# A change to a kernel

A Trainium2 kernel in Tile. Each change is traced through the code before it is run; then its result is given, and at the end why.

## The inputs

From the reference program:

~~~python
kernel_name = 'mk_flamingo_gated_d1_seqx_r8_f94d82'
~~~

The reference program's inputs, by name, type and shape:

~~~text
x: float32 [64, 128, 128]
ctx_1024: float32 [64, 77, 128]
g_xattn: float32 [1]
g_ffn: float32 [1]
L0_xattn_Wk: float32 [128, 128]
L0_xattn_Wq: float32 [128, 128]
L0_xattn_Wv: float32 [128, 128]
L0_ffn_sim_matrix: float32 [128, 16]
L0_ffn_gates: float32 [16]
L0_ffn_q_proj: float32 [16, 128, 128]
L0_ffn_k_proj: float32 [16, 128, 128]
L0_ffn_v_proj: float32 [16, 128, 128]
L0_ffn_o_proj: float32 [16, 128, 128]
~~~

## The kernel

This version passes the check below. Parts that the changes do not touch are left out, as marked.

~~~python
import math
import numpy as np
from contextlib import ExitStack
import concourse.bass as bass
import concourse.tile as tile
from concourse import mybir
from concourse.masks import make_identity
from concourse._compat import with_exitstack
F32 = mybir.dt.float32
BF16 = mybir.dt.bfloat16
I32 = mybir.dt.int32
AF = mybir.ActivationFunctionType
ALU = mybir.AluOpType
AX = mybir.AxisListType
LN_EPS = 1e-5
NORM_EPS = 1e-12
@with_exitstack
def gated_xattn_moe_kernel(
    ctx: ExitStack,
    tc: tile.TileContext,
    x: bass.AP,
    cx: bass.AP,
# ... lines 23 to 34 left out
):
    nc = tc.nc
    B, T, C = x.shape
    S = cx.shape[1]
    E = sim.shape[1]
    P = 128
    assert T == P and C == P and S <= P
    G = 4
    NG = B // G
    NT = G * T
    RB = 8
    assert RB * E == P
    PAIRS = [
        tuple(int(e, 16) for e in pair)
# ... lines 49 to 56 left out
    NPAIR = len(PAIRS)
    NTILE = B * T // P
    NFIX = 2 * NTILE
    NMORE = 104
    HALF = NTILE // 2
    SPARE = HALF - 1
    def grown(k):
        if k == 0:
            return 0, 0
        spread = 6 + 0.3 * k
        return max(0, math.ceil(1.44 * k - spread)), math.floor(1.44 * k + spread)
    def tiles_at(j):
        at = [t for t in range(HALF) if grown(t)[0] <= j < grown(t + 1)[1]]
        for k in range(HALF, 0, -1):
            if NMORE - grown(k)[1] <= j < NMORE - grown(k - 1)[0]:
                at.append(NTILE - k)
        if grown(HALF)[0] <= j < NMORE - grown(HALF)[0]:
            at.append(SPARE)
        return min(at), max(at)
    assert sorted(PAIRS) == [(a, b) for a in range(E) for b in range(a + 1, E)]
    NI = 256
    LIFT = 1024.0
    assert LIFT > G * T
    NOFF = 5
    NB = 16
    assert NFIX + NMORE <= NI and NFIX == P
    ROW = C + E
    SROW = ROW + 8
    SCALE = 1.0 / math.sqrt(C)
    LATER = mybir.DependencyInfo(mybir.DependencyClass.NoSync, mybir.DependencyReason.DATA)
    FP16 = mybir.dt.float16
    SYNC = mybir.DependencyInfo(mybir.DependencyClass.Sync, mybir.DependencyReason.DATA)
    IN_RANGE = "made on the chip from counts that add up to the number of tokens"
    const = ctx.enter_context(tc.tile_pool(name="const", bufs=1))
    dram = ctx.enter_context(tc.tile_pool(name="dram", bufs=1, space=bass.MemoryType.DRAM))
    xrow = dram.tile([B * T, ROW], F32, tag="xrow", name="xrow")
    qkvrow = dram.tile([B * T, 3 * C], F32, tag="qkvrow", name="qkvrow")
    orow = dram.tile([B * T, C], F32, tag="orow", name="orow")
    ident = const.tile([P, P], F32, tag="ident", name="ident")
    make_identity(nc, ident)
    WST = 4 * C
    w_all = const.tile([P, E, WST], F32, tag="w_all", name="w_all")
    w_flat = w_all.rearrange("p e c -> p (e c)")
    SLOT = {"q": 0, "k": 1, "v": 2, "o": 3}
    def proj(n, e):
        return w_all[:, e, SLOT[n] * C : (SLOT[n] + 1) * C]
    tg_x = const.tile([P, 1], F32, tag="tg_x", name="tg_x")
    tg_f = const.tile([P, 1], F32, tag="tg_f", name="tg_f")
    std = const.tile([P, B], F32, tag="std", name="std")
    flag = const.tile([1, 1], I32, tag="flag", name="flag")
    def softmax(small, psc, ex, n, scale=None, many=G, scaled=False):
        nm = small.tile([P, G], F32, tag="nm", name=f"nm_{n}")[:, :many]
        nc.vector.tensor_reduce(nm, psc, AX.X, ALU.max, negate=True)
# ... lines 110 to 113 left out
        sums = small.tile([P, G], F32, tag="sums", name=f"sums_{n}")[:, :many]
# ... lines 115 to 124 left out
    def transposed(bank, pool, src, rows, cols, tag, n, copy=None, many=G, later=None):
        pt = bank(f"pt_{tag}_{n}")
        for j in range(many):
            made = nc.tensor.transpose(
                pt[:cols, j * rows : (j + 1) * rows],
                src[:, j, :],
                ident[:rows, :rows],
            )
            if later is not None and j == 0:
                tc.add_manual_dep(made.ins, later.ins.name, LATER, reason="between stages")
        dst = pool.tile([cols, G * rows], F32, tag=tag, name=f"{tag}_{n}")
        (copy or nc.scalar.copy)(dst[:, : many * rows], pt[:cols, : many * rows])
        return dst
    def between(bank, n, old, kind):
        unused = bank("unused")
        for k in range(n):
            new = nc.tensor.matmul(unused[:, :P], ident, ident, start=True, stop=True)
            if k == 0:
                tc.add_manual_dep(new.ins, old.ins.name, kind, reason="between stages")
            else:
                tc.add_manual_dep(new.ins, done.ins.name, LATER, reason="between stages")
            done = new
        return done
    def by_batch(rows, b0, n, lo, hi):
        return rows[b0 * T : (b0 + n) * T, lo:hi].rearrange("(b t) c -> t b c", t=T)
    def in_steps(streams, at_once=1):
        running, step = [], 0
        while streams or running:
            for _ in range(at_once if step == 0 else 1):
                if streams:
                    running.append(streams.pop(0))
            for s in list(running):
                if next(s, "done") == "done":
                    running.remove(s)
            step += 1
    @with_exitstack
    def first_stage(ctx, keep, begun):
        con = ctx.enter_context(tc.tile_pool(name="con_a", bufs=1))
        io = ctx.enter_context(tc.tile_pool(name="io", bufs=8))
        rows = ctx.enter_context(tc.tile_pool(name="rows", bufs=5))
        work = ctx.enter_context(tc.tile_pool(name="work", bufs=3))
        small = ctx.enter_context(tc.tile_pool(name="small", bufs=6))
        route_p = ctx.enter_context(tc.tile_pool(name="route", bufs=2))
        ps = ctx.enter_context(tc.tile_pool(name="ps_a", bufs=8, space=bass.MemoryType.PSUM))
        def c(tag, shape, dtype=F32):
            return con.tile(shape, dtype, tag=tag, name=tag)
        def bank(name, dtype=F32):
            return ps.tile([P, 512 if dtype == F32 else 1024], dtype, tag="tmp", name=name)
        def iota(name, shape, pattern, base, mult, dtype=F32):
            raw = c(f"{name}_i", shape, I32)
            nc.gpsimd.iota(raw, pattern=pattern, base=base, channel_multiplier=mult)
            done = c(name, shape, dtype)
            nc.gpsimd.tensor_copy(done, raw)
            return done
        def load(g):
            xt = io.tile([P, G, ROW], F32, tag="xt", name=f"xt_{g}")
            nc.sync.dma_start(xt[:, :, 0:C], x[g * G : (g + 1) * G].rearrange("b t c -> t b c"))
            ct = io.tile([S, G, C], F32, tag="ct", bufs=4, name=f"ct_{g}")
            nc.sync.dma_start(ct, cx[g * G : (g + 1) * G].rearrange("b s c -> s b c"))
            return xt, ct
# ... lines 185 to 193 left out
        loaded = {g: load(g) for g in range(3)}
        mhalf = c("mhalf", [P, 2 * RB])
# ... lines 196 to 232 left out
        def routing_constants():
            rank = iota("rank", [P, E], [[-1, E]], E, 0)
            identb = c("identb", [P, P], BF16)
            nc.gpsimd.tensor_copy(identb, ident)
            onesb = c("onesb", [P, P], BF16)
            nc.gpsimd.memset(onesb, 1.0)
            below = keep.tile([P, P], F32, tag="below", name="below")
            nc.gpsimd.affine_select(
                below,
                ones,
                pattern=[[1, P]],
                compare_op=ALU.is_gt,
                fill=0.0,
                base=0,
                channel_multiplier=-1,
            )
            belowb = keep.tile([P, P], BF16, tag="belowb", name="belowb")
            nc.gpsimd.tensor_copy(belowb, below)
            made["below"] = below
            made["lifted"] = c("lifted", [P, P], BF16)
            nc.vector.scalar_tensor_tensor(
                made["lifted"], ident, LIFT, below, ALU.mult, ALU.add
            )
            return rank, identb, onesb, belowb
        def pair_constants():
            table = np.zeros((NPAIR, E), np.float32)
            for n, (a, b) in enumerate(PAIRS):
                table[n, [a, b]] = 1.0
            wide = np.zeros((RB, E, RB, NPAIR), np.float32)
            for j in range(RB):
                wide[j, :, j, :] = table.T
            tables = (table, wide.reshape(P, RB * NPAIR))
            member = keep.tile([NPAIR, E], BF16, tag="member", name="member")
            members = c("members", [P, RB, NPAIR], BF16)
            for to, rows in zip((member, members.rearrange("p b n -> p (b n)")), tables):
                held = nc.inline_tensor(rows.astype(mybir.dt.np(BF16)), name=f"pairs_{len(rows)}")
                nc.scalar.dma_start(to, held.ap())
            tiles = np.arange(NTILE)
            before_t = (tiles[:, None] < tiles).astype(np.float32)
            before_t[:, HALF:] = np.where(tiles[:, None] >= tiles[HALF:], -1.0, 0.0)
            sums_t = np.ones((NTILE, NTILE + 1), np.float32)
            sums_t[:, :HALF] = tiles[:, None] <= tiles[:HALF]
            sums_t[:, HALF:NTILE] = tiles[:, None] >= tiles[HALF:]
            table = np.zeros((P, 4), np.float32)
            for t in range(NTILE):
                table[[t, NTILE + t], 0] = t + 1
                table[[t, NTILE + t], 1] = NFIX - 2 - 3 * t + (0 if t < HALF else NFIX + NMORE)
                k = t + 1 if t < HALF else NTILE - t
                lo, hi = grown(k)
                table[t, 2:] = -2 * k - (lo + hi) / 2, ((hi - lo) / 2 + 0.25) ** 2
            table[NTILE, 2:] = -NFIX - NMORE / 2, (NMORE / 2 + 0.25) ** 2
            spread = keep.tile([NTILE, 3 * NTILE + 1], BF16, tag="spread", name="spread")
            limits = const.tile([P, 4], F32, tag="limits", name="limits")
            wide = np.concatenate([before_t, before_t, sums_t], 1)
            for to, rows in ((spread, wide.astype(mybir.dt.np(BF16))), (limits, table)):
                nc.scalar.dma_start(to, nc.inline_tensor(rows, name=f"tiles_{rows.shape[1]}").ap())
            tok, b = np.arange(P)[:, None], np.arange(B)[None, :]
            t0 = np.repeat(T * np.arange(NTILE)[None, :], P, 0) - (P / 2 - 0.5)
            rest = (SPARE * C, SPARE * 3 * C, SPARE * SROW, 0, SPARE * SROW + ROW)
            last = np.zeros((P, 1))
            last[:NOFF, 0] = rest
            rounds = np.repeat(T * NB * np.arange(B // NB)[None, :] - 1, P, 0)
            wide = np.concatenate([tok + T * (b % NB) + 1, t0, t0 + T, rounds, last], 1)
            facts = const.tile([P, wide.shape[1]], F32, tag="facts", name="facts")
            whole = np.repeat(np.concatenate([np.arange(P) - (P / 2 - 0.5), T * np.arange(NTILE)])[None, :], P, 0)
            whole_h = keep.tile([P, P + NTILE], FP16, tag="whole", name="whole")
            half, t_no = np.arange(P)[:, None] // NTILE, np.arange(P)[:, None] % NTILE - SPARE
            two = np.arange(E // 2)[None, :]
            parts = np.zeros((P, 3, E // 2, NOFF))
            parts[:, 0, :, 0] = C * t_no
            parts[:, 0, :, 1] = 3 * C * t_no
            for o in (2, 4):
                parts[:, 0, :, o] = 128 * t_no
                parts[:, 1, :, o] = (SROW - 128) * t_no
            parts[:, 0, :, 3] = WST * (2 * two + half)
            parts[:, 2, :, 4] = 2 * two + half - E
            more = np.concatenate(
                [np.repeat(np.arange(1, NI + 1)[None, :], P, 0), parts.reshape(P, -1)], 1
            )
            items_b = const.tile([P, more.shape[1]], BF16, tag="items_b", name="items_b")
            for to, rows in ((facts, wide), (whole_h, whole), (items_b, more)):
                rows = rows.astype(mybir.dt.np(to.dtype))
                nc.scalar.dma_start(to, nc.inline_tensor(rows, name=f"facts_{rows.shape[1]}").ap())
            return member, members, spread, limits, facts, whole_h, items_b
        within = keep.tile([P, B], F32, tag="within", name="within")
        pairT = keep.tile([NPAIR, B * T], BF16, tag="pairT", name="pairT")
        in_group = keep.tile([NPAIR, NG], F32, tag="in_group", name="in_group")
        before = keep.tile([NPAIR, NG + 1], F32, tag="before", name="before")
        nc.gpsimd.memset(before[:, 0:1], 0.0)
        active = keep.tile([P, B], F32, tag="active", name="active")
        def statistics(st, src):
            for j in range(G):
                nc.vector.bn_stats(st[:, j, :], src[:, j, 0:C])
        def variance(st, n, nb, more=0.0):
            d, cv = (
                small.tile([P, RB], F32, tag=t, name=f"{t}_{n}")[:, 0:nb] for t in ("apart", "cv")
            )
            st = st[:, 0:nb, :]
            nc.vector.tensor_tensor(d, st[:, :, 1], st[:, :, 4], ALU.subtract)
            nc.vector.tensor_tensor(cv, st[:, :, 2], st[:, :, 5], ALU.add)
            nc.vector.scalar_tensor_tensor(d, d, C / 4.0, d, ALU.mult, ALU.mult)
            nc.vector.scalar_tensor_tensor(cv, cv, more, d, ALU.add, ALU.add)
            return cv
        def centre_weights(e):
            pc = bank(f"pc_{e}")
            at = w_all[:, e, 0 : 3 * C]
            nc.tensor.matmul(pc[:, : 3 * C], centre, at, start=True, stop=True)
            nc.scalar.copy(at, pc[:, : 3 * C])
        made = {"pairs": pair_constants()}
        WEIGHTS_AT = {3: ("q", q_proj), 5: ("k", k_proj), 7: ("v", v_proj), 9: ("o", o_proj)}
        unit_of = [(g // 2, g % 2, 2) for g in range(NG - 2)]
        unit_of += [(NG // 2 - 1, 0, 1), (NG // 2, 0, 1)]
        def group(g):
            u, h, n = unit_of[g]
            b_u, nb = (g - h) * G, n * G
            xt, ct = loaded.pop(g)
            if g + 3 < NG:
                loaded[g + 3] = load(g + 3)
            if g in WEIGHTS_AT:
                which, src = WEIGHTS_AT[g]
                nc.sync.dma_start(
                    w_all[:, :, SLOT[which] * C : (SLOT[which] + 1) * C], src.rearrange("e c h -> c e h")
                )
            xT = transposed(bank, work, xt[:, :, 0:C], P, C, "xT", g)
            ctT = transposed(bank, work, ct, S, C, "ctT", g)
            if h == 0:
                st = small.tile([P, RB, nc.vector.BN_STATS_DIM], F32, tag="st", name=f"st_x_{u}")
                statistics(st[:, 0:G, :], xt)
            if g == 0:
                made["route"] = routing_constants()
            yield
            if h == 0:
                if n > 1:
                    statistics(st[:, G:nb, :], loaded[g + 1][0])
                rs_u = variance(st, f"x_{u}", nb, C * LN_EPS)
                nc.gpsimd.tensor_tensor(rs_u, rs_u, mhalf[:, 0:nb], ALU.pow)
                made[u] = (
                    rows.tile([P, RB, ROW], F32, tag="xr", name=f"xr_{u}"),
                    small.tile([P, RB, nc.vector.BN_STATS_DIM], F32, tag="st2", name=f"st2_{u}"),
                    rs_u,
                )
            xr, st2, rs_u = made[u]
            mine = slice(h * G, (h + 1) * G)
            rs = rs_u[:, mine]
            pk = bank(f"pk_{g}")
            nc.tensor.matmul(pk[:, : G * S], qk, ctT, start=True, stop=True)
            keysT = keys[g % 3]
            nc.scalar.copy(keysT[:, :, :S], pk[:, : G * S].rearrange("p (b s) -> p b s", b=G))
            vals = work.tile([S, G, ROW], F32, tag="vals", bufs=5, name=f"vals_{g}")
            for k in range(0, G, 2):
                pv = bank(f"pv_{g}_{k}")[:S, : 2 * ROW].rearrange("s (b c) -> s b c", b=2)
                for j in range(2):
                    nc.tensor.matmul(
# ... lines 386 to 403 left out
            ex = work.tile([P, G, S], F32, tag="ex", name=f"ex_{g}")
# ... lines 405 to 408 left out
            gsum = small.tile([P, G], F32, tag="gsum", name=f"gsum_{g}")
# ... lines 410 to 431 left out
            yield
            statistics(st2[:, mine, :], x1)
            if g >= NG - E // 4:
                for e in range(4):
                    centre_weights((g - NG + E // 4) * 4 + e)
            if h + 1 < n:
                return
            del made[u]
            xr = xr[:, 0:nb, :]
            cv = variance(st2, f"f_{u}", nb)
            rstd, rn, var, big = (
                small.tile([P, RB], F32, tag=t, name=f"{t}_{u}")[:, 0:nb]
                for t in ("rstd", "rn", "var", "big")
            )
            nc.vector.tensor_scalar(var, cv, 1.0 / C, LN_EPS, ALU.mult, ALU.add)
            nc.vector.scalar_tensor_tensor(big, var, NORM_EPS * NORM_EPS, cv, ALU.mult, ALU.max)
            nc.gpsimd.tensor_tensor(rn, big, mhalf[:, 0:nb], ALU.pow)
            yield
            yield
            rank, identb, onesb, belowb = made["route"]
            full = [P, nb, E]
            def t3(tag, dtype=F32):
                return route_p.tile([P, RB, E], dtype, tag=tag, name=f"{tag}_{u}")[:, 0:nb, :]
            def t2(tag):
                return route_p.tile([P, RB], F32, tag=tag, name=f"{tag}_{u}")[:, 0:nb]
            def over_experts(a):
                return a[:, :, None].to_broadcast(full)
            def over_batches(a):
                return a[:, None, :].to_broadcast(full)
            lg = t3("lg")
            read = nc.vector.tensor_tensor(lg, xr[:, :, C:ROW], over_experts(rn), ALU.mult)
            tc.add_manual_dep(read.ins, made["att"].ins.name, LATER, reason="power takes long")
            power = nc.gpsimd.tensor_tensor(rstd, var, mhalf[:, 0:nb], ALU.pow)
            tc.add_manual_dep(power.ins, read.ins.name, SYNC, reason="wanted later")
            nc.gpsimd.tensor_tensor(std[:, b_u : b_u + nb], var, rstd, ALU.mult)
            nc.vector.tensor_tensor(lg, lg, over_batches(gate_sb), ALU.subtract)
            w = t3("w")
            nc.scalar.activation(w, lg, AF.Exp)
            picked = []
            left = lg
            top = None
            for i in range(2):
                m = t2(f"m{i}")
                nc.vector.tensor_reduce(m, left, AX.X, ALU.max)
                if i == 0:
                    top = m
                at = t3(f"at{i}")
                nc.vector.tensor_tensor(at, left, over_experts(m), ALU.is_equal)
                nc.vector.tensor_tensor(at, at, over_batches(rank), ALU.mult)
                first = t2(f"first{i}")
                nc.vector.tensor_reduce(first, at, AX.X, ALU.max)
                one = t3(f"one{i}")
                nc.vector.tensor_tensor(one, over_batches(rank), over_experts(first), ALU.is_equal)
                picked.append(one)
                if i == 0:
                    left = t3("left")
                    nc.vector.scalar_tensor_tensor(left, one, -1e30, lg, ALU.mult, ALU.add)
            two = t3("two", BF16)
            nc.vector.tensor_add(two, picked[0], picked[1])
            yield
            members = made["pairs"][1]
            pt = bank(f"pt_two_{u}", BF16)
            nc.tensor.transpose(pt[: nb * E, :P], two.rearrange("p b e -> p (b e)"), identb)
            twoT = work.tile([P, P], BF16, tag="twoT", name=f"twoT_{u}")[: nb * E, :]
            nc.scalar.copy(twoT, pt[: nb * E, :P])
            none = t2("none")
            nc.vector.tensor_scalar(none, top, 0.0, None, ALU.is_le)
            mask = t3("mask")
            nc.vector.tensor_tensor(mask, two, over_experts(none), ALU.mult)
            nc.vector.scalar_tensor_tensor(mask, lg, 0.0, mask, ALU.is_gt, ALU.max)
            nc.vector.tensor_reduce(active[:, b_u : b_u + nb], mask, AX.X, ALU.add)
            nc.vector.scalar_tensor_tensor(w, w, 1.0, mask, ALU.max, ALU.mult)
            tot = t2("tot")
            nc.vector.tensor_reduce(tot, w, AX.X, ALU.add)
            nc.vector.reciprocal(tot, tot)
            nc.vector.tensor_mul(tot, tot, rstd)
            nc.vector.tensor_tensor(xr[:, :, C:ROW], w, over_experts(tot), ALU.mult)
            nc.sync.dma_start(by_batch(xrow, b_u, nb, 0, ROW), xr)
            yield
            at = work.tile([P, RB, NPAIR], BF16, tag="at", bufs=2, name=f"at_{u}")
            for k in range(n):
                gg = g - h + k
                po = bank(f"po_{gg}")[:, : G * NPAIR]
                nc.tensor.matmul(
                    po, twoT, members[: nb * E, k * G : (k + 1) * G, :], start=True, stop=True
                )
                nc.scalar.activation(
                    at[:, k * G : (k + 1) * G, :].rearrange("p b n -> p (b n)"),
                    po,
                    AF.Relu,
                    bias=minus1,
                )
                pp = bank(f"pp_{gg}")
                for j in range(G):
                    nc.tensor.matmul(
                        pp[:NPAIR, j * P : (j + 1) * P],
                        members[: nb * E, k * G + j, :],
                        twoT,
                        start=True,
                        stop=True,
                    )
                nc.scalar.activation(
                    pairT[:, gg * NT : (gg + 1) * NT],
                    pp[:NPAIR, :],
                    AF.Relu,
                    bias=minus1[:NPAIR],
                    accum_out=in_group[:, gg : gg + 1],
                )
                nc.gpsimd.tensor_tensor(
                    before[:, gg + 1 : gg + 2],
                    before[:, gg : gg + 1],
                    in_group[:, gg : gg + 1],
                    ALU.add,
                )
            yield
            for k in range(n):
                b0 = b_u + k * G
                mine = at[:, k * G : (k + 1) * G, :]
                pr = bank(f"pr_{b0}")[:, : G * NPAIR].rearrange("p (b n) -> p b n", b=G)
                nc.tensor.matmul(pr, made["lifted"], mine, start=True, stop=False)
                for j in range(G - 1):
                    left = G - 1 - j
                    nc.tensor.matmul(
                        pr[:, j + 1 :, :],
                        onesb,
                        mine[:, j : j + 1, :].to_broadcast([P, left, NPAIR]),
                        start=False,
                        stop=(left == 1),
                    )
                nc.vector.tensor_reduce(within[:, b0 : b0 + G], pr, AX.X, ALU.max)
        in_steps([group(g) for g in range(NG)])
        most = small.tile([P, 1], F32, tag="most", name="most")
        nc.vector.tensor_reduce(most, active, AX.X, ALU.max)
        pm = bank("pm")
        nc.tensor.transpose(pm[:1, :P], most, ident)
        most1 = keep.tile([1, 1], F32, tag="most1", name="most1")
        nc.vector.tensor_reduce(most1, pm[:1, :P], AX.X, ALU.max)
        begun.update(
            most1=most1,
            within=within, pairT=pairT, before=before, belowb=belowb_of(made), pairs=made["pairs"], below=made["below"], keep=keep
        )
    def belowb_of(made):
        return made["route"][3]
    @with_exitstack
    def order(ctx, begun, place_i, source, ahead):
        within, pairT, before, belowb, below, keep = (
            begun[n] for n in ("within", "pairT", "before", "belowb", "below", "keep")
        )
        member, _, spread, limits, facts, whole, items_b = begun["pairs"]
# ... lines 581 to 583 left out
        sp = ctx.enter_context(tc.tile_pool(name="order", bufs=1))
        ps = ctx.enter_context(tc.tile_pool(name="ps_o", bufs=1, space=bass.MemoryType.PSUM))
        def t(tag, shape, dtype=F32):
            return keep.tile(shape, dtype, tag=tag, name=tag)
        def bank(tag):
            return ps.tile([P, 512], F32, tag=tag, name=tag)
        MID, COARSE = P / 2 - 0.5, 1.5 * 2.0**30
        num = before[:, NG : NG + 1]
        po = bank("po")
# ... lines 593 to 631 left out
        met = const.tile([P, E], F32, tag="met", name="met")
# ... lines 633 to 638 left out
        pr = bank("pr")
# ... lines 640 to 658 left out
        at_lo = sp.tile([P, B, P], FP16, tag="at_lo", name="at_lo")
        at_hi = sp.tile([P, B, NTILE], FP16, tag="at_hi", name="at_hi")
        at_id = sp.tile([P, B, NTILE], FP16, tag="at_id", name="at_id")
        K = 8
        for b0 in range(0, B, K):
# ... lines 664 to 686 left out
        R = [P, B // NB, NTILE]
# ... lines 688 to 697 left out
    def list_items(sp, bank, ahead, met, limits, facts, items_b, items):
        def t(tag, shape, dtype=F32):
            return sp.tile(shape, dtype, tag=tag, name=tag)
        rest_off = facts[:NOFF, 3 * B + B // NB :]
        H = E // 2
# ... lines 703 to 710 left out
        for half in range(2):
# ... lines 712 to 722 left out
        for k in range(H):
            is_nth = sp.tile([P, NI], BF16, tag="is_nth", bufs=3, name=f"is_nth_{k}")
# ... lines 725 to 736 left out
    LOADS = 8
    class Offsets:
        def __init__(self, engine, items, row, first, step=0, start=0, beyond=0):
            self.engine, self.items, self.row, self.first = engine, items, row, first
            self.step, self.start, self.end = step, start, start + beyond
            self.most = (E - 1) * WST if row == 3 else (NTILE - 1) * step + self.end
        def of(self, i):
            if i % LOADS == 0:
                at = self.first + i
                _, self.values = nc.values_load_multi_w_load_instructions(
                    self.items[self.row : self.row + 1, at : at + LOADS],
                    engines=(self.engine.engine,),
                    min_val=0,
                    max_val=self.most,
                    skip_runtime_bounds_check_because=IN_RANGE,
                )
            return self.values[i % LOADS]
        def tile_of(self, i):
            lo, hi = tiles_at(i) if self.first == NFIX else (i, i)
            return nc.s_assert_within(
                self.of(i),
                lo * self.step + self.start,
                hi * self.step + self.end,
                skip_runtime_bounds_check_because=IN_RANGE,
            )
    def in_turn(ready, fixed, more, store, writes, ahead):
# ... lines 763 to 771 left out
        def do(lo, hi, is_shared, item):
            nonlocal known, last, shared, run
            while known < min(hi + ahead, NTILE):
                ready(known)
                known += 1
            item()
            last, shared, run = (lo, hi), is_shared, 0 if is_shared else run + 1
# ... lines 779 to 812 left out
        assert stored == NTILE
    def apart(made, new):
        for old in made:
            tc.declare_no_dep(new.ins, old.ins, reason="other rows")
        made.append(new)
    def behind(read, written):
        for s in written:
            tc.add_manual_dep(read.ins, s.ins.name, SYNC, reason="rows from all over")
    @with_exitstack
    def project(ctx, source, items, given, xg, acc):
        xt_pool = ctx.enter_context(tc.tile_pool(name="xt_b", bufs=1))
        slots = ctx.enter_context(tc.tile_pool(name="slots", bufs=8))
        ps = ctx.enter_context(tc.tile_pool(name="ps_b", bufs=8, space=bass.MemoryType.PSUM))
        xT = xt_pool.tile([P, NTILE * P], F32, tag="xT", name="xT")
        nc.vector.memset(xg.rearrange("p (t c) -> p t c", c=SROW)[:, :, ROW:], 0.0)
        def fetch(t):
            nc.gpsimd.indirect_dma_start(
                xg[:, t * SROW : t * SROW + ROW],
                None,
                xrow,
                bass.IndirectOffsetOnAxis(ap=source[:, t : t + 1], axis=0),
            )
        def ready(t):
            pt = ps.tile([P, 512], F32, tag="tmp", name=f"ptx_{t}")
            nc.tensor.transpose(pt[:, :P], xg[:, t * SROW : t * SROW + C], ident)
            nc.scalar.copy(xT[:, t * P : (t + 1) * P], pt[:, :P])
        made = []
        def store(t):
            apart(
                made,
                nc.gpsimd.indirect_dma_start(
                    qkvrow,
                    bass.IndirectOffsetOnAxis(ap=source[:, t : t + 1], axis=0),
                    acc[:, t * 3 * C : (t + 1) * 3 * C],
                    None,
                ),
            )
            if t + LEAD < NTILE:
                fetch(t + LEAD)
# ... lines 852 to 855 left out
        LEAD = 36
        for t in range(LEAD):
            fetch(t)
        def bank(name):
            return ps.tile([P, 512], F32, tag="tmp", name=name)
        list_items(xt_pool, bank, *given, items)
        def weighted(name, slot, w, s, there, add):
            py = ps.tile([P, 512], F32, tag="tmp", name=name)
            products.append(nc.tensor.matmul(
                py[:, : 3 * C], slot, w_flat[:, bass.ds(w, 3 * C)], start=True, stop=True
            ))
            scale = xg[:, bass.ds(s, 1)]
            if add:
                nc.vector.scalar_tensor_tensor(
                    there, py[:, : 3 * C], scale, there, ALU.mult, ALU.add
                )
            else:
                nc.vector.tensor_scalar(there, py[:, : 3 * C], scale, None, ALU.mult)
        def fixed(t, k):
            weighted(
                f"py_{t}_{k}",
                xT[:, t * P : (t + 1) * P],
                at_w[k].of(t),
                at_s[k].tile_of(t),
                acc[:, t * 3 * C : (t + 1) * 3 * C],
                k > 0,
            )
        def more(i):
            slot = slots.tile([P, P], F32, tag="slot", name=f"slot_{i}")
            nc.scalar.copy(slot, xT[:, bass.ds(at_x.tile_of(i), P)])
            there = acc[:, bass.ds(at_acc.tile_of(i), 3 * C)]
            weighted(f"pm_{i}", slot, at_w[2].of(i), at_s[2].tile_of(i), there, True)
# ... lines 888 to 891 left out
    def attend(ctx, place_i, stored, last_product, acc):
        io = ctx.enter_context(tc.tile_pool(name="io_c", bufs=5))
        work = ctx.enter_context(tc.tile_pool(name="work_c", bufs=3))
        small = ctx.enter_context(tc.tile_pool(name="small_c", bufs=4))
        ps = ctx.enter_context(tc.tile_pool(name="ps_c", bufs=8, space=bass.MemoryType.PSUM))
        def bank(name):
            return ps.tile([P, 512], F32, tag="tmp", name=name)
# ... lines 899 to 901 left out
        def load(g):
            b0, n = starts[g], sizes[g]
            qkv = acc[:, b0 * 3 * C : (b0 + n) * 3 * C].rearrange("p (b c) -> p b c", b=n)
            queue = nc.scalar if g == 1 else nc.sync
            behind(queue.dma_start(qkv, by_batch(qkvrow, b0, n, 0, 3 * C)), stored)
            return qkv
        loaded = {g: load(g) for g in range(5)}
        made = []
        idle = between(bank, 42, last_product, LATER)
        def group(g):
            b0, n = starts[g], sizes[g]
            qkv = loaded.pop(g)
            if g + 5 < len(sizes):
                loaded[g + 5] = load(g + 5)
            scale = lambda to, at: nc.scalar.mul(to, at, SCALE)
            qT = transposed(
                bank, work, qkv[:, :, 0:C], P, C, "qT", g, copy=scale, many=n,
                later=idle if g == 0 else None,
            )
            kT = transposed(
                bank, work, qkv[:, :, C : 2 * C], P, C, "kT", g, copy=nc.vector.tensor_copy, many=n
            )
            yield
            psc = bank(f"psc2_{g}").rearrange("p (b s) -> p b s", s=P)[:, :n, :]
            for j in range(n):
                nc.tensor.matmul(
                    psc[:, j, :],
                    qT[:, j * P : (j + 1) * P],
                    kT[:, j * P : (j + 1) * P],
                    start=True,
                    stop=True,
                )
            ex = work.tile([P, G, T], F32, tag="ex2", name=f"ex2_{g}")[:, :n, :]
            sums = softmax(small, psc, ex, f"f_{g}", many=n, scaled=True)
            yield
            gsum = small.tile([P, G], F32, tag="gsum2", name=f"gsum2_{g}")[:, :n]
            nc.vector.reciprocal(gsum, sums)
            nc.vector.scalar_tensor_tensor(
                gsum, gsum, tg_f, std[:, b0 : b0 + n], ALU.mult, ALU.mult
            )
            exT = transposed(bank, work, ex, P, P, "ex2T", g, many=n)
            yield
            po = bank(f"po_{g}").rearrange("p (b c) -> p b c", c=C)[:, :n, :]
            for j in range(n):
                nc.tensor.matmul(
                    po[:, j, :],
                    exT[:, j * P : (j + 1) * P],
                    qkv[:, j, 2 * C : 3 * C],
                    start=True,
                    stop=True,
                )
            o = io.tile([P, G, C], F32, tag="o", name=f"o_{g}")
            nc.vector.tensor_tensor(
                o[:, :n, :], po, gsum[:, :, None].to_broadcast([P, n, C]), ALU.mult
            )
            for j in range(n):
                b = b0 + j
                apart(
                    made,
                    nc.gpsimd.indirect_dma_start(
                        orow,
                        bass.IndirectOffsetOnAxis(ap=place_i[:, b : b + 1], axis=0),
                        o[:, j, :],
                        None,
                    ),
                )
# ... lines 968 to 970 left out
    def output(ctx, source, items, xg, scattered, acc):
        io = ctx.enter_context(tc.tile_pool(name="io_d", bufs=6))
        slots = ctx.enter_context(tc.tile_pool(name="slots_d", bufs=8))
        ps = ctx.enter_context(tc.tile_pool(name="ps_d", bufs=8, space=bass.MemoryType.PSUM))
# ... lines 975 to 978 left out
        def bank(name):
            return ps.tile([P, 512], F32, tag="tmp", name=name)
        idle = between(bank, 18, scattered[-4], SYNC)
        def fetch(t):
            n = sizes[t]
            og = io.tile([P, G, C], F32, tag="og", name=f"og_{t}")[:, :n, :]
            queue = nc.scalar if t == 1 else nc.sync
            behind(queue.dma_start(og, by_batch(orow, t, n, 0, C)), scattered)
            pt = bank(f"pto_{t}")
            for j in range(n):
                new = nc.tensor.transpose(pt[:, j * P : (j + 1) * P], og[:, j, :], ident)
                if t == 0:
                    tc.add_manual_dep(new.ins, idle.ins.name, LATER, reason="between stages")
            nc.scalar.copy(oT[:, t * P : (t + n) * P], pt[:, : n * P])
        made = []
        def store(t):
            apart(
                made,
                nc.gpsimd.indirect_dma_start(
                    rows_out,
                    bass.IndirectOffsetOnAxis(ap=source[:, t : t + 1], axis=0),
                    xg[:, t * SROW : t * SROW + C],
                    None,
                ),
            )
# ... lines 1004 to 1007 left out
        def ready(t):
            if t in sizes:
                fetch(t)
        def weighted(name, slot, w, s, there):
            py = ps.tile([P, 512], F32, tag="tmp", name=name)
            nc.tensor.matmul(
                py[:, :C], slot, w_flat[:, 3 * C :][:, bass.ds(w, C)], start=True, stop=True
            )
            scale = xg[:, bass.ds(s, 1)]
            nc.vector.scalar_tensor_tensor(there, py[:, :C], scale, there, ALU.mult, ALU.add)
        def fixed(t, k):
            there = xg[:, t * SROW : t * SROW + C]
            weighted(
                f"pz_{t}_{k}", oT[:, t * P : (t + 1) * P], at_w[k].of(t), at_s[k].tile_of(t), there
            )
        def more(i):
            slot = slots.tile([P, P], F32, tag="slot", name=f"slot_{i}")
            nc.scalar.copy(slot, oT[:, bass.ds(at_x.tile_of(i), P)])
            there = xg[:, bass.ds(at_acc.tile_of(i), C)]
            weighted(f"pn_{i}", slot, at_w[2].of(i), at_s[2].tile_of(i), there)
        in_turn(ready, fixed, more, store, False, 3)
    @with_exitstack
    def dense(ctx):
        io = ctx.enter_context(tc.tile_pool(name="io_f", bufs=2))
        work = ctx.enter_context(tc.tile_pool(name="work_f", bufs=1))
        small = ctx.enter_context(tc.tile_pool(name="small_f", bufs=2))
        scaled = ctx.enter_context(tc.tile_pool(name="scaled", bufs=4))
        wide = ctx.enter_context(tc.tile_pool(name="wide", bufs=1))
        rows = ctx.enter_context(
            tc.tile_pool(name="rows_f", bufs=2, space=bass.MemoryType.DRAM)
        )
        ps_acc = ctx.enter_context(
            tc.tile_pool(name="ps_acc", bufs=4, space=bass.MemoryType.PSUM)
        )
        ps = ctx.enter_context(tc.tile_pool(name="ps_f", bufs=4, space=bass.MemoryType.PSUM))
        def bank(name):
            return ps.tile([P, 512], F32, tag="tmp", name=name)
        for g in range(NG):
            xw = io.tile([P, G, ROW], F32, tag="xw", name=f"xw_{g}")
# ... lines 1047 to 1050 left out
            row = rows.tile([E, NT], F32, tag="row", name=f"row_{g}")
            nc.sync.dma_start(row, wT)
            wb = wide.tile([P, E, NT], F32, tag="wb", name=f"wb_{g}")
# ... lines 1054 to 1057 left out
            acc = {n: ps_acc.tile([P, NT], F32, tag="acc", name=f"acc_{n}_{g}") for n in "qkv"}
            for e in range(E):
                xs = scaled.tile([P, NT], F32, tag="xs", name=f"xs_{g}_{e}")
# ... lines 1061 to 1066 left out
            for n in "qkv":
                qkvT[n] = work.tile([P, G, T], F32, tag=f"{n}Td", name=f"{n}Td_{g}")
# ... lines 1069 to 1075 left out
            ex = work.tile([P, G, T], F32, tag="ex3", name=f"ex3_{g}")
            sums = softmax(small, psc, ex, f"d_{g}")
            gsum = small.tile([P, G], F32, tag="gsum3", name=f"gsum3_{g}")
# ... lines 1079 to 1092 left out
            oT = work.tile([P, NT], F32, tag="oTd", name=f"oTd_{g}")
            nc.scalar.copy(oT, po)
            acc_o = ps_acc.tile([P, NT], F32, tag="acc", name=f"acc_o_{g}")
            for e in range(E):
                zs = scaled.tile([P, NT], F32, tag="xs", name=f"zs_{g}_{e}")
# ... lines 1098 to 1101 left out
            yT = work.tile([P, G, T], F32, tag="yTd", name=f"yTd_{g}")
# ... lines 1103 to 1116 left out
    place_i = const.tile([P, B], I32, tag="place_i", name="place_i")
    source = const.tile([P, NTILE], I32, tag="source", name="source")
    items = const.tile([NOFF, NI], I32, tag="items", name="items")
    ahead = const.tile([P, E + 1], F32, tag="ahead", name="ahead")
    begun = {}
    with tc.tile_pool(name="keep_a", bufs=1) as keep:
        first_stage(keep, begun)
        acc_pool = ctx.enter_context(tc.tile_pool(name="acc", bufs=1, side="right"))
        acc = acc_pool.tile([P, NTILE * 3 * C], F32, tag="acc", name="acc")
# ... lines 1126 to 1132 left out
    with tc.If(most_active < 3) as sparse:
        with tc.tile_pool(name="ordered", bufs=1) as ordered:
            xg = ordered.tile([P, NTILE * SROW], F32, tag="xg", name="xg")
# ... lines 1136 to 1142 left out
_INS = [
# ... lines 1144 to 1157 left out
_OUTS = [((64, 128, 128), "float32")]
def kernel(**inputs):
# ... lines 1160 to 1166 left out
    for name in _INS:
        a = _np.ascontiguousarray(inputs[name])
        arrays[f"in_{name}_dram"] = a
        args.append(nc.dram_tensor(f"in_{name}_dram", a.shape, _mybir.dt.from_np(a.dtype), kind="ExternalInput").ap())
    for i, (shape, dtype) in enumerate(_OUTS):
        dt = _mybir.dt.from_np(_np.dtype(dtype))
        args.append(nc.dram_tensor(f"out_{i}_dram", shape, dt, kind="ExternalOutput").ap())
# ... lines 1174 to 1179 left out
~~~

## The check

Each version is built for the chip and then run in the instruction-level simulator with its race detector on. The run must end, and the outputs must be finite and agree with the reference within bounds. A version can fail by a data race, a semaphore race, a deadlock, NaN or inf, wrong values, a read of memory that it has not written, or a refusal by the build. The simulator fills memory that was never written with NaN and refuses most reads of bytes that still belong to an earlier tile. Tile gives a tile its slot at its first write; tiles of one tag take their slots in the order in which the code first writes them, while other ready work may be reordered; a deadlock over slots is found when the kernel is built. The race detector takes semaphore waits and drains, with what follows from them, as order. Queue order serves between TensorE's matmuls and transposes, except in the row-tile case below; on another engine it does not order a compute instruction's write after an earlier compute instruction's read, whatever the distance. It also counts as data races, when nothing orders them, two engines on one PSUM bank and 32-partition quadrant, reads included; two matmuls from different row tiles of one tiling mode into one bank and quadrant; and two Pool instructions in which different Q7 cores both read or both write the same 16 partitions, the cores being counted from each operand's start partition. A wait on an engine's compute instruction covers its earlier compute instructions. Most reads of SBUF or PSUM bytes last written under another tensor's name are refused, padding included.

## Change 1, to the kernel above

~~~diff
--- before.py
+++ after.py
@@ -44,6 +44,9 @@
     NT = G * T
     RB = 8
     assert RB * E == P
+    UNITS = (2, 4, 4, 3, 2, 1)
+    assert sum(UNITS) == NG
+    MOST = max(UNITS) * G
     PAIRS = [
         tuple(int(e, 16) for e in pair)
         for pair in (
@@ -161,7 +164,7 @@
     def first_stage(ctx, keep, begun):
         con = ctx.enter_context(tc.tile_pool(name="con_a", bufs=1))
         io = ctx.enter_context(tc.tile_pool(name="io", bufs=8))
-        rows = ctx.enter_context(tc.tile_pool(name="rows", bufs=5))
+        rows = ctx.enter_context(tc.tile_pool(name="rows", bufs=3))
         work = ctx.enter_context(tc.tile_pool(name="work", bufs=3))
         small = ctx.enter_context(tc.tile_pool(name="small", bufs=6))
         route_p = ctx.enter_context(tc.tile_pool(name="route", bufs=2))
@@ -325,7 +328,7 @@
                 nc.vector.bn_stats(st[:, j, :], src[:, j, 0:C])
         def variance(st, n, nb, more=0.0):
             d, cv = (
-                small.tile([P, RB], F32, tag=t, name=f"{t}_{n}")[:, 0:nb] for t in ("apart", "cv")
+                small.tile([P, MOST], F32, tag=t, name=f"{t}_{n}")[:, 0:nb] for t in ("apart", "cv")
             )
             st = st[:, 0:nb, :]
             nc.vector.tensor_tensor(d, st[:, :, 1], st[:, :, 4], ALU.subtract)
@@ -340,8 +343,32 @@
             nc.scalar.copy(at, pc[:, : 3 * C])
         made = {"pairs": pair_constants()}
         WEIGHTS_AT = {3: ("q", q_proj), 5: ("k", k_proj), 7: ("v", v_proj), 9: ("o", o_proj)}
-        unit_of = [(g // 2, g % 2, 2) for g in range(NG - 2)]
-        unit_of += [(NG // 2 - 1, 0, 1), (NG // 2, 0, 1)]
+        unit_of = [(u, h, n) for u, n in enumerate(UNITS) for h in range(n)]
+        x_st = {}
+        def begin_x(k):
+            p, half = k // 2, k % 2
+            if half == 0:
+                x_st[p] = small.tile([P, RB, nc.vector.BN_STATS_DIM], F32, tag="st", name=f"st_x_{p}")
+            statistics(x_st[p][:, half * G : (half + 1) * G, :], (loaded.get(k) or taken)[0])
+            if half == 1:
+                rs = variance(x_st.pop(p), f"x_{p}", RB, C * LN_EPS)
+                nc.gpsimd.tensor_tensor(rs, rs, mhalf[:, 0:RB], ALU.pow)
+                made["x", p] = rs
+        def ranks(b0, mine):
+            pr = bank(f"pr_{b0}")[:, : G * NPAIR].rearrange("p (b n) -> p b n", b=G)
+            nc.tensor.matmul(pr, made["lifted"], mine, start=True, stop=False)
+            for j in range(G - 1):
+                left = G - 1 - j
+                nc.tensor.matmul(
+                    pr[:, j + 1 :, :],
+                    made["route"][2],
+                    mine[:, j : j + 1, :].to_broadcast([P, left, NPAIR]),
+                    start=False,
+                    stop=(left == 1),
+                )
+            nc.vector.tensor_reduce(within[:, b0 : b0 + G], pr, AX.X, ALU.max)
+        taken = []
+        X_AHEAD = 1
         def group(g):
             u, h, n = unit_of[g]
             b_u, nb = (g - h) * G, n * G
@@ -355,25 +382,24 @@
                 )
             xT = transposed(bank, work, xt[:, :, 0:C], P, C, "xT", g)
             ctT = transposed(bank, work, ct, S, C, "ctT", g)
+            if g == 0:
+                taken[:] = [xt]
+                begin_x(0)
+                made["route"] = routing_constants()
+            elif g + X_AHEAD < NG:
+                begin_x(g + X_AHEAD)
+            yield
+            if g == 0:
+                for k in range(1, 1 + X_AHEAD):
+                    begin_x(k)
             if h == 0:
-                st = small.tile([P, RB, nc.vector.BN_STATS_DIM], F32, tag="st", name=f"st_x_{u}")
-                statistics(st[:, 0:G, :], xt)
-            if g == 0:
-                made["route"] = routing_constants()
-            yield
-            if h == 0:
-                if n > 1:
-                    statistics(st[:, G:nb, :], loaded[g + 1][0])
-                rs_u = variance(st, f"x_{u}", nb, C * LN_EPS)
-                nc.gpsimd.tensor_tensor(rs_u, rs_u, mhalf[:, 0:nb], ALU.pow)
                 made[u] = (
-                    rows.tile([P, RB, ROW], F32, tag="xr", name=f"xr_{u}"),
-                    small.tile([P, RB, nc.vector.BN_STATS_DIM], F32, tag="st2", name=f"st2_{u}"),
-                    rs_u,
-                )
-            xr, st2, rs_u = made[u]
+                    rows.tile([P, MOST, ROW], F32, tag="xr", name=f"xr_{u}"),
+                    small.tile([P, MOST, nc.vector.BN_STATS_DIM], F32, tag="st2", bufs=3, name=f"st2_{u}"),
+                )
+            xr, st2 = made[u]
             mine = slice(h * G, (h + 1) * G)
-            rs = rs_u[:, mine]
+            rs = made["x", g // 2][:, (g % 2) * G : (g % 2 + 1) * G]
             pk = bank(f"pk_{g}")
             nc.tensor.matmul(pk[:, : G * S], qk, ctT, start=True, stop=True)
             keysT = keys[g % 3]
@@ -440,7 +466,7 @@
             xr = xr[:, 0:nb, :]
             cv = variance(st2, f"f_{u}", nb)
             rstd, rn, var, big = (
-                small.tile([P, RB], F32, tag=t, name=f"{t}_{u}")[:, 0:nb]
+                small.tile([P, MOST], F32, tag=t, bufs=3, name=f"{t}_{u}")[:, 0:nb]
                 for t in ("rstd", "rn", "var", "big")
             )
             nc.vector.tensor_scalar(var, cv, 1.0 / C, LN_EPS, ALU.mult, ALU.add)
@@ -451,9 +477,9 @@
             rank, identb, onesb, belowb = made["route"]
             full = [P, nb, E]
             def t3(tag, dtype=F32):
-                return route_p.tile([P, RB, E], dtype, tag=tag, name=f"{tag}_{u}")[:, 0:nb, :]
+                return route_p.tile([P, MOST, E], dtype, tag=tag, name=f"{tag}_{u}")[:, 0:nb, :]
             def t2(tag):
-                return route_p.tile([P, RB], F32, tag=tag, name=f"{tag}_{u}")[:, 0:nb]
+                return route_p.tile([P, MOST], F32, tag=tag, name=f"{tag}_{u}")[:, 0:nb]
             def over_experts(a):
                 return a[:, :, None].to_broadcast(full)
             def over_batches(a):
@@ -477,6 +503,8 @@
                     top = m
                 at = t3(f"at{i}")
                 nc.vector.tensor_tensor(at, left, over_experts(m), ALU.is_equal)
+                if n > 1:
+                    yield
                 nc.vector.tensor_tensor(at, at, over_batches(rank), ALU.mult)
                 first = t2(f"first{i}")
                 nc.vector.tensor_reduce(first, at, AX.X, ALU.max)
@@ -490,10 +518,13 @@
             nc.vector.tensor_add(two, picked[0], picked[1])
             yield
             members = made["pairs"][1]
-            pt = bank(f"pt_two_{u}", BF16)
-            nc.tensor.transpose(pt[: nb * E, :P], two.rearrange("p b e -> p (b e)"), identb)
-            twoT = work.tile([P, P], BF16, tag="twoT", name=f"twoT_{u}")[: nb * E, :]
-            nc.scalar.copy(twoT, pt[: nb * E, :P])
+            twoTs = []
+            for c in range(0, nb, RB):
+                m = min(RB, nb - c) * E
+                pt = bank(f"pt_two_{u}_{c}", BF16)
+                nc.tensor.transpose(pt[:m, :P], two[:, c : min(c + RB, nb), :].rearrange("p b e -> p (b e)"), identb)
+                twoTs.append(work.tile([P, P], BF16, tag="twoT", bufs=4, name=f"twoT_{u}_{c}")[:m, :])
+                nc.scalar.copy(twoTs[-1], pt[:m, :P])
             none = t2("none")
             nc.vector.tensor_scalar(none, top, 0.0, None, ALU.is_le)
             mask = t3("mask")
@@ -508,15 +539,17 @@
             nc.vector.tensor_tensor(xr[:, :, C:ROW], w, over_experts(tot), ALU.mult)
             nc.sync.dma_start(by_batch(xrow, b_u, nb, 0, ROW), xr)
             yield
-            at = work.tile([P, RB, NPAIR], BF16, tag="at", bufs=2, name=f"at_{u}")
             for k in range(n):
                 gg = g - h + k
+                at = work.tile([P, G, NPAIR], BF16, tag="at", bufs=4, name=f"at_{gg}")
+                twoT = twoTs[k * G // RB]
+                on, k0 = twoT.shape[0], k * G % RB
                 po = bank(f"po_{gg}")[:, : G * NPAIR]
                 nc.tensor.matmul(
-                    po, twoT, members[: nb * E, k * G : (k + 1) * G, :], start=True, stop=True
+                    po, twoT, members[:on, k0 : k0 + G, :], start=True, stop=True
                 )
                 nc.scalar.activation(
-                    at[:, k * G : (k + 1) * G, :].rearrange("p b n -> p (b n)"),
+                    at.rearrange("p b n -> p (b n)"),
                     po,
                     AF.Relu,
                     bias=minus1,
@@ -525,7 +558,7 @@
                 for j in range(G):
                     nc.tensor.matmul(
                         pp[:NPAIR, j * P : (j + 1) * P],
-                        members[: nb * E, k * G + j, :],
+                        members[:on, k0 + j, :],
                         twoT,
                         start=True,
                         stop=True,
@@ -543,22 +576,11 @@
                     in_group[:, gg : gg + 1],
                     ALU.add,
                 )
-            yield
-            for k in range(n):
-                b0 = b_u + k * G
-                mine = at[:, k * G : (k + 1) * G, :]
-                pr = bank(f"pr_{b0}")[:, : G * NPAIR].rearrange("p (b n) -> p b n", b=G)
-                nc.tensor.matmul(pr, made["lifted"], mine, start=True, stop=False)
-                for j in range(G - 1):
-                    left = G - 1 - j
-                    nc.tensor.matmul(
-                        pr[:, j + 1 :, :],
-                        onesb,
-                        mine[:, j : j + 1, :].to_broadcast([P, left, NPAIR]),
-                        start=False,
-                        stop=(left == 1),
-                    )
-                nc.vector.tensor_reduce(within[:, b0 : b0 + G], pr, AX.X, ALU.max)
+                if k > 0:
+                    ranks(b_u + (k - 1) * G, before_at)
+                before_at = at
+                yield
+            ranks(b_u + (n - 1) * G, at)
         in_steps([group(g) for g in range(NG)])
         most = small.tile([P, 1], F32, tag="most", name="most")
         nc.vector.tensor_reduce(most, active, AX.X, ALU.max)
@@ -847,14 +869,11 @@
                     None,
                 ),
             )
-            if t + LEAD < NTILE:
-                fetch(t + LEAD)
         at_x = Offsets(nc.scalar, items, 0, NFIX, P)
         at_acc = Offsets(nc.vector, items, 1, NFIX, 3 * C)
         at_w = [Offsets(nc.tensor, items, 3, first) for first in (0, NTILE, NFIX)]
         at_s = [Offsets(nc.vector, items, 4, first, SROW, C, E) for first in (0, NTILE, NFIX)]
-        LEAD = 36
-        for t in range(LEAD):
+        for t in range(NTILE):
             fetch(t)
         def bank(name):
             return ps.tile([P, 512], F32, tag="tmp", name=name)
~~~

### Trace

**1. The diff in order.**
- `UNITS = (2, 4, 4, 3, 2, 1)`: units of 1 to 4 groups, `MOST` = 16.
- Pool `rows`: `bufs` 5 to 3, tile `xr` to 16 batches.
- `variance`: tags `apart` and `cv` become [P, 16].
- `unit_of`, `begin_x`, `x_st`, `made["x", p]`, `taken`: input statistics made by pairs of groups.
- `ranks`: the old last section as a helper (PSUM tag `tmp`, `within`).
- `group`: calls `begin_x`, `st2` with 3 buffers, `rs` from the pair.
- `rstd`, `rn`, `var`, `big`: [P, 16], 3 buffers. `t3`, `t2`: 16 batches.
- A `yield` inside the two-pick loop, only if `n > 1`.
- `twoT` in chunks of 8 batches, 4 buffers. `at` per group, 4 buffers.
- One `yield` per k in the pair loop, `ranks` one section later.
- `project`: `LEAD` goes, all 64 `fetch` calls come first.

**2. Does `begin_x` find its inputs?** `in_steps` starts group g at step g and runs older groups first.
- Group 0 pops `loaded[0]`, so `loaded.get(0)` is None and `taken[0]` is xt_0.
- At step 1 group 0 runs `begin_x(1)` before group 1 pops `loaded[1]`. `made["x", 0]` exists before both `rs` reads.
- Middle: group 6 runs `begin_x(7)` with `loaded[7]` present, and its next section reads `made["x", 3]`.
- Last: group 14 runs `begin_x(15)`; group 15 skips it.

The statistics tile has both halves written before `variance` reads 8 batches. Closed by `if half == 1:`.

**3. Do the chunks of `twoT` have legal shapes?** Unit 3 has nb = 12. c = 0 gives m = 128 and c = 8 gives m = 4 * 16 = 64. For k = 2, `k * G // RB` = 1, `on` = 64 and `k0` = 0, so `members[:64, 0:4, :]` meets a 64-row `twoT`. `members` holds row j*16+e for batch j, so rows 0..63 are the right ones. Unit 1 with k = 3 gives chunk 1 and `k0` = 4. The PSUM chunk is at most [128, 128] bf16 in one bank. The loop variable `c` hides the helper `c` inside `group`; no printed line of `group` calls that helper.

**4. Do three `xr` slots suffice?** Let s be the number of steps from a group's start to its `x1`; the hidden lines hold some of it, the same for all groups. After `x1`, a unit with n > 1 has `yield` (statistics), `yield`, `yield` (`lg`, +3), two inner yields (+4, +5), `yield` (mask and the DMA, +6). Unit 2 ends with group 9, so its DMA is traced at 15+s. Unit 5 is group 15, with `x1` at 15+s. If xr is first filled together with `x1`, group 9 runs first in that step and the slot is released by earlier code. The exact line of xr's first write is left out. Unit 0 (7+s) against unit 3 (10+s), and unit 1 (11+s) against unit 4 (13+s), have more room.

**5. The unit of one group has no inner yield. Where does its work fall?** Unit 4 is groups 13 and 14 with n = 2. Group 14 does:
- 15+s statistics, 17+s `lg`, 18+s and 19+s the picks, 20+s mask
- 21+s k = 0 (gg = 13)
- 22+s k = 1 (gg = 14)

Unit 5 is group 15 with n = 1:
- 16+s statistics, 18+s `lg` and both picks without a yield
- 19+s mask
- 20+s k = 0 (gg = 15)

So unit 5, begun one step later, reaches the pair loop one step before unit 4 does, and two before gg = 14.

**6. Does the overtaking hurt slots?** Route tag `one1` is first written by unit 3 at 17+s, unit 5 at 18+s and unit 4 at 19+s; unit 4 takes unit 3's slot, last read at 17+s. For `lg`, unit 5 at 18+s takes unit 3's, last read in the same step by the older group 12. `twoT`: unit 5 at 19+s reuses unit 2's first chunk, last read at 17+s. `at` in `work`: writes run 16, 17, 18, 19, 19, 20, 20, 21, 21, 22 (+s), and each fifth one finds its predecessor read. No slot cycle.

**7. Does the overtaking hurt a chained value?** The pair loop ends with a GpSimd add of `before[:, gg : gg + 1]` and `in_group[:, gg : gg + 1]` into `before[:, gg + 1 : gg + 2]`. It is a running sum over groups, so column gg must have been written by group gg - 1.
- gg = 0 reads column 0, written by `nc.gpsimd.memset(before[:, 0:1], 0.0)`.
- gg = 10 (unit 3, k = 0) is at 19+s; gg = 9 (unit 2, k = 3) is at 19+s in the older group 9. In order.
- gg = 13 is at 21+s in group 14; gg = 12 (unit 3, k = 2) is at 21+s in group 12. In order.
- gg = 15 is at 20+s. It reads `before[:, 15:16]`, whose only writer is gg = 14, at 22+s.

Tile tracks dependencies in traced order, so it sees a read of column 15 and a later write of it, and orders the write behind the read. It cannot make the read wait.

**8. Could anything else have filled column 15?** `before` is [NPAIR, 17] in `keep`, bufs=1. The memset covers column 0 alone; every other printed write before `order` is this add. At step 20+s columns 1 to 12 are written (gg = 11 is unit 3's k = 1 in that same step), while 13, 14 and 15 are not. The read hits bytes never written, which the simulator holds as NaN. The sum lands in `before[:, 16:17]`, which `order` takes as `num`. The hidden part of a group shifts both groups by the same s, so it does not change the comparison.

**9. Remaining places: space.** Growth is `rows` +4608 bytes, route tags about +9088, `apart` and `cv` +384, `twoT` +256, about 14 KiB per partition. Several tiles of `con` and `work` are left out, so no total can be formed.

**10. Remaining places: `project`.** Each `fetch(t)` writes its own 144 columns of a 152-column stretch of `xg`, after the memset of the other 8. Moving 28 of them ahead only puts writes before the reads in `ready` and `weighted`. `store` does not touch `xg`. `ranks` uses `start=True` on its first matmul over all four batches, and the rest accumulate into one bank held by one group.

**11. Weighing.** Slots, chunk shapes, statistics and fetches hold in the printed lines. The certain fault, on every schedule, is the read of column 15 of `before` two steps before its writer. It should show as a read of unwritten memory, with NaN as the nearest other description because the fill value would spread from there.

Verdict before the run: it reads memory that it has not written, or goes out of bounds (chance of passing: 4 in 100).

### Result

The version read memory that it had not written, or went out of bounds.

~~~text
RuntimeError: Attempt to read data for sbuf tensor before_170 (id: 44) accessed memory that's uninitialized
~~~

## Trying a fix

Steps 5, 7 and 8 found it. The refused tensor `before_170` (id 44) is the tile `before`, whose column 15 gg = 15 reads before gg = 14 writes it. The fault is the condition `if n > 1:`; unit 5 must not overtake unit 4.

~~~diff
--- before.py
+++ after.py
@@ -504,6 +504,5 @@
                 at = t3(f"at{i}")
                 nc.vector.tensor_tensor(at, left, over_experts(m), ALU.is_equal)
-                if n > 1:
-                    yield
+                yield
                 nc.vector.tensor_tensor(at, at, over_batches(rank), ALU.mult)
                 first = t2(f"first{i}")
~~~

With both inner yields, group 15 masks at 21+s and adds at 22+s. Group 14 runs first in that step and has written column 15. The `at` tile of gg = 15 reuses that of gg = 11, last read at 21+s; its `twoT` reuses unit 2's second chunk, last read at 19+s. Route tags now follow unit order. No tile grows. A second fault hidden behind the stopped run, in left-out lines or the early fetches, is the remaining risk. Chance of passing: 88 in 100.

The patched version passed the check.

The pass confirms that the unconditional `yield` removes the refused read. It is a cure: gg = 15 now follows gg = 14. It gives up the shorter path of the one-group unit; units and buffers stay. The pass does not show that other `UNITS` are safe: 4 followed by 2 would overtake again, and `assert sum(UNITS) == NG` would allow it. The patched version was not run on a chip.

## Why change 1 failed

Tile keeps dependencies in the order in which the code emits instructions, here the section order of `in_steps`. A read emitted before any writer gets only a write-after-read edge. Before the change each unit's links lay in one section, a fixed distance after its last group, so they followed unit order. A chip would be harmed too: column 16, taken as `num`, would be built from stale bytes (not run).

The trace in hindsight. Steps 5, 7 and 8 decided the case and hold in the recount. Step 9's growth adds up to 4608 + 9088 + 384 + 256 = 14336 bytes, and the slot orders of step 6 also recount.

Step 4 rested on left-out lines for the first write of `xr`, and step 9 could form no total. The pass of the patched version, which keeps the three `rows` buffers and the 16-batch tiles, settles both for that version. It likewise clears the early `fetch` calls of step 10 under the check.

To carry over. When generator sections are interleaved by step and a `yield` depends on unit size, tabulate the step of every link in a running sum across units, including the short last unit, and check that each column's writer is emitted before its reader.
